# A change to a kernel

A Trainium2 kernel in raw Bass. Each change is traced through the code before it is run; then its result is given, and at the end why.

## The inputs

From the reference program:

~~~python
kernel_name = 'mk_adj_preln_d1_adj_r2_2fc3c0'
_drawn_inputs = setup_inputs
def setup_inputs(seed: int=0):
    np.random.seed(seed)
    _w = jnp.asarray
    def _rec_inputs():
        import jax
        import jax.numpy as jnp
        _gk = jax.random.key(seed)
        x = -0.0005146 + 1 * jax.random.normal(jax.random.fold_in(_gk, 1), (8, 1024, 128), jnp.float32)
        _w = (1.0 + jnp.arange(1024, dtype=jnp.float32)) ** (-0.5)
        _w = _w / _w.mean()
        _pij = jnp.clip(0.0078125 * _w[:, None] * _w[None, :], 0.0, 1.0)
        _a = jax.random.uniform(jax.random.fold_in(_gk, 2), (8, 1024, 1024)) < _pij
        adj = _a.astype(jnp.int32)
        return (x, adj)
    x, adj = _rec_inputs()
    def _L0_gnn_setup():
        import jax, jax.numpy as jnp
        import numpy as np
        B, N, C, OUT, S = (4, 1024, 128, 128, 25)
        DENSITY = 0.008
        key = jax.random.key(seed)
        kA, kX, kW = jax.random.split(key, 3)
        A = jax.random.bernoulli(kA, DENSITY, (B, N, N)).astype(jnp.int32)
        X = jax.random.normal(kX, (B, N, C), dtype=jnp.float32)
        W = jax.random.normal(kW, (2 * C, OUT), dtype=jnp.float32) * np.float32(1.0 / np.sqrt(2 * C))
        b = jnp.zeros((OUT,), dtype=jnp.float32)
        return {'A': A, 'X': X, 'W': W, 'b': b}
    _L0_gnn_all = _L0_gnn_setup()
    _L0_gnn_in = {k: v for k, v in _L0_gnn_all.items() if k in ('W', 'b')}
    del _L0_gnn_all
    return {'x': x, 'adj': adj, 'L0_gnn_W': _L0_gnn_in['W'], 'L0_gnn_b': _L0_gnn_in['b']}
def setup_inputs(seed=0):
    import zlib
    import numpy as np
    out = dict(_drawn_inputs(seed))
    spreads = {'L0_gnn_b': (0.0, 0.1)}
    factors = {}
    for name, (base, spread) in spreads.items():
        noise = np.random.default_rng([zlib.crc32(name.encode()), seed]).standard_normal(out[name].shape)
        drawn = base * np.exp(spread * noise) if base else spread * noise
        out[name] = jnp.asarray(drawn.astype(out[name].dtype))
    for name, factor in factors.items():
        out[name] = (out[name] * factor).astype(out[name].dtype)
    return out
~~~

## The kernel

This version passes the check below.

~~~python
from contextlib import ExitStack, nullcontext
import concourse.bass as bass
from concourse import mybir
F32 = mybir.dt.float32
BF16 = mybir.dt.bfloat16
I32 = mybir.dt.int32
ALU = mybir.AluOpType
ACT = mybir.ActivationFunctionType
AX = mybir.AxisListType
def gnn_layer(nc, x, adj, w, bias, out):
    P = 128
    NBATCH, N, C = x.shape
    OUT = w.shape[1]
    Q = N // P
    TILES = N // P
    SAMPLES = 25
    EPS = 1e-5
    PARTS = 3
    MARK = 128.0
    MIN_LEVELS = 3
    KVALS = 32
    SLOTS = 4
    PAIRS = NBATCH // 2
    LAST = PAIRS - 1
    N_CONSTS = 11
    x_v = x.rearrange("b (p q) c -> b p (q c)", q=Q)
    out_v = out.rearrange("b (p q) c -> b p (q c)", q=Q)
    adj_v = adj.rearrange("b (t p) j -> b t p j", p=P)
    ctx = ExitStack()
    with ctx:
        def sb(name, shape, dt):
            return ctx.enter_context(nc.sbuf_tensor(name, shape, dt))
        def ps(name, shape, dt):
            return ctx.enter_context(nc.psum_tensor(name, shape, dt))
        def sem(name):
            return ctx.enter_context(nc.semaphore(name))
        ident_b = sb("ident_b", [P, P], BF16)
        ident_f = sb("ident_f", [P, P], F32)
        rank_w = sb("rank_w", [P, P], BF16)
        ones_row = sb("ones_row", [P, N], BF16)
        level_val = sb("level_val", [P, KVALS], F32)
        half = sb("half", [P, Q], F32)
        w_sb = sb("w_sb", [P, 2, OUT], F32)
        bias_row = sb("bias_row", [1, OUT], F32)
        ones_f = sb("ones_f", [1, P], F32)
        adj_in = sb("adj_in", [P, SLOTS, N], I32)
        sign = sb("sign", [P, 2, N], BF16)
        mask = sb("mask", [P, 2, TILES, N], BF16)
        degree = sb("degree", [P, 2, TILES], F32)
        degree_all = sb("degree_all", [P, 2, TILES], F32)
        degree_int = sb("degree_int", [P, 2, TILES], I32)
        prefix = sb("prefix", [P, N], BF16)
        mask_t = sb("mask_t", [P, 2, Q, P], BF16)
        rank = sb("rank", [P, 2, TILES, Q * P], BF16)
        count_max = sb("count_max", [P, 2, TILES], F32)
        count_all = sb("count_all", [P, 2, TILES], F32)
        levels_int = sb("levels_int", [P, 2, TILES], I32)
        x_in = sb("x_in", [P, 2, Q, C], F32)
        x_skip = sb("x_skip", [P, 2, Q, C], F32)
        trash = sb("trash", [P, Q, C], BF16)
        neg_mean = sb("neg_mean", [P, Q], F32)
        sq_sum = sb("sq_sum", [P, Q], F32)
        var_eps = sb("var_eps", [P, Q], F32)
        rstd = sb("rstd", [P, Q], F32)
        h_norm = sb("h_norm", [P, Q, C], F32)
        h = sb("h", [P, 2, Q, C], F32)
        h_parts = sb("h_parts", [P, 2, PARTS, Q, C], BF16)
        h_rest = sb("h_rest", [P, Q, C], F32)
        h_t = sb("h_t", [P, 2, Q, P], F32)
        onehot = sb("onehot", [P, 2, Q, P], BF16)
        level_top = sb("level_top", [P, 2, P], F32)
        agg = sb("agg", [P, 2, N], F32)
        relu = sb("relu", [P, Q, OUT], F32)
        y = sb("y", [P, 2, Q, OUT], F32)
        gathered = ps("gathered", [P, 2, Q, P], F32)
        mask_tp = ps("mask_tp", [P, Q, P], BF16)
        rank_ps = ps("rank_ps", [P, Q, P], F32)
        misc = ps("misc", [P, 512], F32)
        counts = misc[:, 0:TILES * Q].rearrange("p (t q) -> p t q", q=Q)
        def projection():
            return misc[:, P:P + OUT]
        s_passed = {e: sem("passed_" + e) for e in ("SP", "Activation", "Pool", "DVE", "PE")}
        s_consts = sem("consts")
        s_weights = sem("weights")
        s_x = [sem(f"x_loaded{k}") for k in range(2)]
        s_skip = [sem(f"x_skip_loaded{k}") for k in range(2)]
        s_adj = [sem(f"adj_loaded{k}") for k in range(SLOTS)]
        s_stored = [sem(f"stored{k}") for k in range(2)]
        s_signed = sem("signed")
        s_masked = sem("masked")
        s_deg_all = sem("degree_all_done")
        s_deg_int = sem("degree_int_done")
        s_capped = sem("capped")
        s_transposed = sem("mask_transposed")
        s_mask_t = sem("mask_t_copied")
        s_ranked = sem("ranked")
        s_counted = sem("counted")
        s_rank_sb = sem("rank_copied")
        s_cmax = sem("count_max_done")
        s_call = sem("count_all_done")
        s_levels = sem("levels_known")
        s_mean = sem("neg_mean_done")
        s_sq = sem("sq_sum_done")
        s_var = sem("var_done")
        s_rstd = sem("rstd_done")
        s_norm = sem("h_norm_done")
        s_h = sem("h_done")
        s_hi = sem("h_hi_done")
        s_rest = sem("h_rest_done")
        s_mid = sem("h_mid_done")
        s_lo = sem("h_lo_done")
        s_h_tp = sem("h_transposed")
        s_h_t = sem("h_t_copied")
        s_onehot = sem("onehot_ready")
        s_gathered = sem("level_gathered")
        s_top = sem("level_top_done")
        s_agg = sem("agg_ready")
        s_proj = sem("projected")
        s_relu = sem("relu_done")
        s_y = sem("y_ready")
        block = ctx.enter_context(nc.Block())
        def number(pair, par):
            return 2 * pair + par
        def following(pair, par):
            return (pair, 1) if par == 0 else (pair + 1, 0)
        def previous(pair, par):
            return (pair, 0) if par == 1 else (pair - 1, 1)
        def where(eng, cond):
            return nullcontext() if cond is True else eng.If(cond)
        def earlier(n):
            return n if type(n) is int else n & 0xFFFF
        def wait_alone(eng, semaphore, value):
            eng.wait_ge(semaphore, value)
            if type(value) is not int:
                eng.sem_inc(s_passed[eng.engine.name], 1)
        def has_next(pair, par):
            return True if par == 0 else pair < LAST
        def has_second_next(pair, par):
            return pair < LAST
        def has_previous(pair, par):
            return True if par == 1 else pair > 0
        @block.sync
        def _(sp):
            def existing(b):
                return b if type(b) is int else nc.s_assert_within(
                    b, 0, NBATCH - 1, skip_runtime_bounds_check_because="the loop's branches bound it")
            def load_x(pair, par):
                sp.dma_start(x_in[:, par, :, :].rearrange("p q c -> p (q c)"),
                             x_v[existing(number(pair, par))]).then_inc(s_x[par], 16)
            def load_tile(b, t):
                sp.dma_start(adj_in[:, t % SLOTS, :], adj_v[existing(b), t]).then_inc(s_adj[t % SLOTS], 16)
            for t in range(SLOTS):
                load_tile(0, t)
            load_x(0, 0)
            sp.dma_start(w_sb[:, :, :], w.rearrange("(g p) o -> p g o", p=P)).then_inc(s_weights, 16)
            sp.dma_start(bias_row[:, :], bias.rearrange("(a o) -> a o", a=1)).then_inc(s_weights, 16)
            load_x(0, 1)
            for u in range(SLOTS, 2 * TILES):
                sp.wait_ge(s_signed, u - SLOTS + 1)
                load_tile(u // TILES, u % TILES)
            with sp.Fori(0, PAIRS) as pair:
                for par in range(2):
                    b = number(pair, par)
                    with where(sp, pair > 0):
                        wait_alone(sp, s_y, earlier(b - 1))
                    sp.dma_start(x_skip[:, par, :, :].rearrange("p q c -> p (q c)"),
                                 x_v[b]).then_inc(s_skip[par], 16)
                    with where(sp, has_second_next(pair, par)):
                        wait_alone(sp, s_norm, b + 1)
                        load_x(pair + 1, par)
                        for t in range(TILES):
                            wait_alone(sp, s_signed, TILES * (b + 2) + t - SLOTS + 1)
                            load_tile(b + 2, t)
                    with where(sp, has_previous(pair, par)):
                        sp.wait_ge(s_y, earlier(b))
                        sp.dma_start(out_v[existing(b - 1)], y[:, 1 - par, :, :].rearrange("p q c -> p (q c)")
                                     ).then_inc(s_stored[1 - par], 16)
            sp.wait_ge(s_y, NBATCH)
            sp.dma_start(out_v[NBATCH - 1], y[:, 1, :, :].rearrange("p q c -> p (q c)")).then_inc(s_stored[1], 16)
            for par in range(2):
                sp.wait_ge(s_stored[par], 16 * PAIRS)
        @block.scalar
        def _(act):
            def mask_tile(pair, par, t):
                act.wait_ge(s_adj[t % SLOTS], 16 * (TILES // SLOTS * number(pair, par) + t // SLOTS + 1))
                nc.scalar.activation(sign[:, t % 2, :], adj_in[:, t % SLOTS, :], ACT.Sign).then_inc(s_signed, 1)
                act.wait_ge(s_signed, TILES * number(pair, par) + t + 1)
                nc.scalar.activation(mask[:, par, t, :], sign[:, t % 2, :], ACT.Square,
                                     accum_out=degree[:, par, t:t + 1]).then_inc(s_masked, 1)
            def mask_t_copy(b, t, first=False):
                u = TILES * b + t
                if not first:
                    act.wait_ge(s_counted, u - 1)
                act.wait_ge(s_transposed, u + 1)
                nc.scalar.activation(mask_t[:, t % 2, :, :], mask_tp[:, :, :], ACT.Copy).then_inc(s_mask_t, 1)
            def rank_copy(b, par, t):
                act.wait_ge(s_ranked, TILES * b + t + 1)
                nc.scalar.activation(rank[:, par, t, :], rank_ps[:, :, :].rearrange("p q n -> p (q n)"),
                                     ACT.Copy).then_inc(s_rank_sb, 1)
            def norm_stats(pair, par):
                act.wait_ge(s_x[par], 16 * (pair + 1))
                for q in range(Q):
                    last = nc.scalar.activation(trash[:, q, :], x_in[:, par, q, :], ACT.Copy, scale=-1.0 / C,
                                                accum_out=neg_mean[:, q:q + 1])
                last.then_inc(s_mean, 1)
                act.wait_ge(s_mean, number(pair, par) + 1)
                for q in range(Q):
                    last = nc.scalar.activation(trash[:, q, :], x_in[:, par, q, :], ACT.Square,
                                                bias=neg_mean[:, q:q + 1], accum_out=sq_sum[:, q:q + 1])
                last.then_inc(s_sq, 1)
            def h_and_hi(b, par):
                act.wait_ge(s_norm, b + 1)
                nc.scalar.activation(h[:, par, :, :], h_norm[:, :, :], ACT.Relu).then_inc(s_h, 1)
                act.wait_ge(s_h, b + 1)
                nc.scalar.activation(h_parts[:, par, 0, :, :], h[:, par, :, :], ACT.Copy).then_inc(s_hi, 1)
            def h_mid(b, par):
                act.wait_ge(s_rest, b + 1)
                nc.scalar.activation(h_parts[:, par, 1, :, :], h_rest[:, :, :], ACT.Copy).then_inc(s_mid, 1)
            def relu_copy(b, s):
                act.wait_ge(s_proj, earlier(TILES * b + s + 1))
                nc.scalar.activation(relu[:, s, :], projection(), ACT.Relu).then_inc(s_relu, 1)
            for t in range(TILES):
                mask_tile(0, 0, t)
            norm_stats(0, 0)
            for t in range(TILES):
                mask_t_copy(0, t, first=t < 2)
                if t >= 1:
                    rank_copy(0, 0, t - 1)
                if t == 2:
                    h_and_hi(0, 0)
                if t == 5:
                    h_mid(0, 0)
            rank_copy(0, 0, TILES - 1)
            for t in range(TILES):
                mask_tile(0, 1, t)
            with act.Fori(0, PAIRS) as pair:
                for par in range(2):
                    b = number(pair, par)
                    act.wait_ge(s_h_tp, b + 1)
                    nc.scalar.activation(h_t[:, par, :, :], rank_ps[:, :, :], ACT.Copy).then_inc(s_h_t, 1)
                    with where(act, has_next(pair, par)):
                        norm_stats(*following(pair, par))
                    with where(act, has_previous(pair, par)):
                        wait_alone(act, s_agg, earlier(b))
                    for s in range(TILES):
                        with where(act, has_next(pair, par)):
                            mask_t_copy(b + 1, s)
                        with where(act, has_second_next(pair, par)):
                            mask_tile(pair + 1, par, s)
                        with where(act, has_next(pair, par)):
                            rank_copy(b + 1, 1 - par, s)
                            if s == 2:
                                h_and_hi(b + 1, 1 - par)
                            if s == 5:
                                h_mid(b + 1, 1 - par)
                        if s == 0:
                            with where(act, pair > 0):
                                wait_alone(act, s_y, earlier(b - 1))
                        with where(act, has_previous(pair, par)):
                            relu_copy(b - 1, s)
            act.wait_ge(s_y, NBATCH - 1)
            for s in range(TILES):
                relu_copy(NBATCH - 1, s)
        @block.gpsimd
        def _(pool):
            nc.gpsimd.memset(ident_b[:, :], 0.0).then_inc(s_consts, 1)
            nc.gpsimd.memset(ident_f[:, :], 0.0).then_inc(s_consts, 1)
            nc.gpsimd.memset(rank_w[:, :], 1.0).then_inc(s_consts, 1)
            nc.gpsimd.memset(ones_row[:, :], 1.0).then_inc(s_consts, 1)
            nc.gpsimd.memset(ones_f[:, :], 1.0).then_inc(s_consts, 1)
            nc.gpsimd.memset(half[:, :], -0.5).then_inc(s_consts, 1)
            nc.gpsimd.iota(level_val[:, :], pattern=[[1, KVALS]], base=int(MARK), channel_multiplier=0,
                           allow_small_or_imprecise_dtypes=True).then_inc(s_consts, 1)
            wait_alone(pool, s_consts, 7)
            for m in (ident_b, ident_f):
                nc.gpsimd.affine_select(out=m[:, :], in_=m[:, :], compare_op=ALU.not_equal, fill=1.0, base=0,
                                        pattern=[[-1, P]], channel_multiplier=1).then_inc(s_consts, 1)
            nc.gpsimd.affine_select(out=rank_w[:, :], in_=rank_w[:, :], compare_op=ALU.is_gt, fill=0.0, base=0,
                                    pattern=[[1, P]], channel_multiplier=-1).then_inc(s_consts, 1)
            wait_alone(pool, s_consts, 10)
            nc.gpsimd.affine_select(out=rank_w[:, :], in_=rank_w[:, :], compare_op=ALU.not_equal, fill=MARK,
                                    base=0, pattern=[[1, P]], channel_multiplier=-1).then_inc(s_consts, 1)
            all_max = bass.bass_isa.ReduceOp.max
            def degrees(b, par):
                wait_alone(pool, s_masked, TILES * b + TILES)
                nc.gpsimd.partition_all_reduce(degree_all[:, par, :], degree[:, par, :], P, all_max
                                               ).then_inc(s_deg_all, 1)
                wait_alone(pool, s_deg_all, b + 1)
                nc.gpsimd.tensor_copy(degree_int[:, par, :], degree_all[:, par, :]).then_inc(s_deg_int, 1)
            def levels(b, par):
                wait_alone(pool, s_cmax, b + 1)
                nc.gpsimd.partition_all_reduce(count_all[:, par, :], count_max[:, par, :], P, all_max
                                               ).then_inc(s_call, 1)
                wait_alone(pool, s_call, b + 1)
                nc.gpsimd.tensor_copy(levels_int[:, par, :], count_all[:, par, :]).then_inc(s_levels, 1)
            def normalise(b, par):
                wait_alone(pool, s_sq, b + 1)
                nc.gpsimd.tensor_scalar(var_eps[:, :], sq_sum[:, :], 1.0 / C, EPS, ALU.mult, ALU.add
                                        ).then_inc(s_var, 1)
                wait_alone(pool, s_var, b + 1)
                nc.gpsimd.tensor_tensor(rstd[:, :], var_eps[:, :], half[:, :], ALU.pow).then_inc(s_rstd, 1)
                wait_alone(pool, s_rstd, b + 1)
                for q in range(Q):
                    last = nc.gpsimd.tensor_scalar(h_norm[:, q, :], x_in[:, par, q, :], neg_mean[:, q:q + 1],
                                                   rstd[:, q:q + 1], ALU.add, ALU.mult)
                last.then_inc(s_norm, 1)
            def split(b, par):
                wait_alone(pool, s_hi, b + 1)
                nc.gpsimd.tensor_tensor(h_rest[:, :, :], h[:, par, :, :], h_parts[:, par, 0, :, :],
                                        ALU.subtract).then_inc(s_rest, 1)
                wait_alone(pool, s_mid, b + 1)
                nc.gpsimd.tensor_tensor(h_parts[:, par, 2, :, :], h_rest[:, :, :], h_parts[:, par, 1, :, :],
                                        ALU.subtract).then_inc(s_lo, 1)
            def add_skip(pair, par):
                wait_alone(pool, s_relu, earlier(TILES * number(pair, par) + TILES))
                wait_alone(pool, s_skip[par], earlier(16 * (pair + 1)))
                nc.gpsimd.tensor_tensor(y[:, par, :, :], relu[:, :, :], x_skip[:, par, :, :], ALU.add
                                        ).then_inc(s_y, 1)
            degrees(0, 0)
            normalise(0, 0)
            split(0, 0)
            levels(0, 0)
            degrees(1, 1)
            with pool.Fori(0, PAIRS) as pair:
                for par in range(2):
                    b = number(pair, par)
                    with where(pool, has_next(pair, par)):
                        normalise(b + 1, 1 - par)
                        split(b + 1, 1 - par)
                    with where(pool, has_previous(pair, par)):
                        before, _ = previous(pair, par)
                        with where(pool, before > 0):
                            wait_alone(pool, s_stored[1 - par], earlier(16 * before))
                        add_skip(*previous(pair, par))
                    with where(pool, has_next(pair, par)):
                        levels(b + 1, 1 - par)
                    with where(pool, has_second_next(pair, par)):
                        degrees(b + 2, par)
            wait_alone(pool, s_stored[1], 16 * (PAIRS - 1))
            add_skip(PAIRS - 1, 1)
        def load_counts(engine, counts_int, least, most):
            return nc.values_load_multi_w_load_instructions(
                counts_int, engines=[engine.engine], min_val=least, max_val=most,
                skip_runtime_bounds_check_because="a row has at most N neighbours")[1]
        @block.vector
        def _(dve):
            level = dve.alloc_register("levels_folded")
            dve.reg_mov(level, 0)
            def cap(b, par):
                wait_alone(dve, s_deg_int, b + 1)
                largest = load_counts(nc.vector, degree_int[0:1, par, :], 0, N)
                for t in range(TILES):
                    with dve.If(largest[t] > SAMPLES):
                        nc.vector.tensor_tensor_scan(prefix[:, :], ones_row[:, :], mask[:, par, t, :], 0.0,
                                                     ALU.mult, ALU.add)
                        dve.drain()
                        nc.vector.scalar_tensor_tensor(mask[:, par, t, :], prefix[:, :], float(SAMPLES),
                                                       mask[:, par, t, :], ALU.is_le, ALU.mult)
                        dve.drain()
            def make_onehot(par, t, k, buf):
                nc.vector.tensor_scalar(onehot[:, bass.ds(buf, 1), :, :].rearrange("p a q n -> p (a q n)"),
                                        rank[:, par, t, :], level_val[:, bass.ds(k, 1)], None,
                                        ALU.is_equal).then_inc(s_onehot, 1)
            def fold_level(par, t, ahead):
                now = dve.snap(level)
                buf = dve.snap(now % 2)
                dve.wait_ge(s_gathered, now + 1)
                nc.vector.tensor_reduce(level_top[:, bass.ds(buf, 1), :].rearrange("p a n -> p (a n)"),
                                        gathered[:, bass.ds(buf, 1), :, :].rearrange("p a q n -> p (a n) q"),
                                        AX.X, ALU.max).then_inc(s_top, 1)
                if ahead is not None:
                    make_onehot(par, *ahead, buf)
                dve.wait_ge(s_top, now + 1)
                here = agg[:, par, P * t:P * (t + 1)]
                last = nc.vector.tensor_tensor(here, here,
                                               level_top[:, bass.ds(buf, 1), :].rearrange("p a n -> p (a n)"),
                                               ALU.max)
                dve.reg_add(level, level, 1)
                return last
            def count_maxima(b, par):
                dve.wait_ge(s_counted, TILES * b + TILES)
                nc.vector.tensor_reduce(count_max[:, par, :], counts, AX.X, ALU.max)
                dve.drain()
                nc.vector.tensor_scalar(count_max[:, par, :], count_max[:, par, :], float(MIN_LEVELS), None,
                                        ALU.max).then_inc(s_cmax, 1)
            dve.wait_ge(s_consts, N_CONSTS)
            cap(0, 0)
            nc.vector.memset(agg[:, 0, :], 0.0).then_inc(s_capped, 1)
            count_maxima(0, 0)
            with dve.Fori(0, PAIRS) as pair:
                for par in range(2):
                    b = number(pair, par)
                    with where(dve, has_next(pair, par)):
                        cap(b + 1, 1 - par)
                    with where(dve, pair > 0):
                        wait_alone(dve, s_proj, earlier(TILES * (b - 1)))
                    nc.vector.memset(agg[:, par, :], 0.0).then_inc(s_capped, 1)
                    wait_alone(dve, s_rank_sb, TILES * b + TILES)
                    wait_alone(dve, s_levels, b + 1)
                    n_levels = list(load_counts(nc.vector, levels_int[0:1, par, :], MIN_LEVELS, SAMPLES))
                    odd = dve.snap(sum(n_levels[1:], n_levels[0]) % 2)
                    n_levels[-1] = dve.snap(n_levels[-1] + odd)
                    make_onehot(par, 0, 0, 0)
                    make_onehot(par, 0, 1, 1)
                    wait_alone(dve, s_capped, b + 2)
                    for t in range(TILES):
                        with dve.Fori(0, n_levels[t] - 2) as k:
                            fold_level(par, t, (t, k + 2))
                        for k in range(2):
                            last = fold_level(par, t, (t + 1, k) if t + 1 < TILES else None)
                    last.then_inc(s_agg, 1)
                    with where(dve, has_next(pair, par)):
                        with where(dve, has_previous(pair, par)):
                            wait_alone(dve, s_relu, earlier(TILES * b))
                        count_maxima(b + 1, 1 - par)
        @block.tensor
        def _(pe):
            level = pe.alloc_register("levels_gathered")
            pe.reg_mov(level, 0)
            def transpose_tile(b, par, t, first=False):
                if not first:
                    pe.wait_ge(s_mask_t, TILES * b + t)
                for q in range(Q):
                    last = nc.tensor.transpose(mask_tp[:, q, :], mask[:, par, t, q:N:Q], ident_b[:, :])
                last.then_inc(s_transposed, 1)
            def rank_tile(b, t):
                u = TILES * b + t
                pe.wait_ge(s_mask_t, u + 1)
                for g in range(2):
                    last = nc.tensor.matmul(rank_ps[:, g * Q // 2:(g + 1) * Q // 2, :], rank_w[:, :],
                                            mask_t[:, t % 2, g * Q // 2:(g + 1) * Q // 2, :], start=True, stop=True)
                last.then_inc(s_ranked, 1)
                for q in range(Q):
                    last = nc.tensor.matmul(counts[:, t, q:q + 1], mask_t[:, t % 2, q, :], ones_row[:, 0:1],
                                            start=True, stop=True)
                last.then_inc(s_counted, 1)
            def project(b, par, s):
                o = projection()
                nc.tensor.matmul(o, ones_f[:, :], bias_row[:, :], start=True, stop=False)
                nc.tensor.matmul(o, h_t[:, par, s, :], w_sb[:, 0, :], start=False, stop=False)
                nc.tensor.matmul(o, agg[:, par, s:N:Q], w_sb[:, 1, :], start=False, stop=True).then_inc(s_proj, 1)
            def gather_level(par, buf, now):
                pe.wait_ge(s_onehot, now + buf + 1)
                for q in range(Q):
                    for part in range(PARTS):
                        last = nc.tensor.matmul(gathered[:, buf, q, :], h_parts[:, par, part, q, :],
                                                onehot[:, buf, q, :], start=(part == 0), stop=(part == PARTS - 1))
                last.then_inc(s_gathered, 1)
            pe.wait_ge(s_consts, N_CONSTS)
            pe.wait_ge(s_capped, 1)
            for t in range(TILES):
                transpose_tile(0, 0, t, first=t == 0)
                if t >= 1:
                    if t >= 2:
                        pe.wait_ge(s_rank_sb, t - 1)
                    rank_tile(0, t - 1)
            pe.wait_ge(s_rank_sb, TILES - 1)
            rank_tile(0, TILES - 1)
            pe.wait_ge(s_weights, 32)
            with pe.Fori(0, PAIRS) as pair:
                for par in range(2):
                    b = number(pair, par)
                    pe.wait_ge(s_h, b + 1)
                    pe.wait_ge(s_rank_sb, TILES * b + TILES)
                    for q in range(Q):
                        last = nc.tensor.transpose(rank_ps[:, q, :], h[:, par, q, :], ident_f[:, :])
                    last.then_inc(s_h_tp, 1)
                    with where(pe, has_next(pair, par)):
                        wait_alone(pe, s_capped, b + 2)
                    wait_alone(pe, s_lo, b + 1)
                    wait_alone(pe, s_levels, b + 1)
                    n_levels = load_counts(nc.tensor, levels_int[0:1, par, :], MIN_LEVELS, SAMPLES)
                    n_pairs = pe.snap((sum(n_levels[1:], n_levels[0]) + 1) // 2)
                    for s in range(TILES):
                        with where(pe, has_next(pair, par)):
                            transpose_tile(b + 1, 1 - par, s)
                        with pe.Fori(n_pairs * s // TILES, n_pairs * (s + 1) // TILES):
                            now = pe.snap(level)
                            for buf in range(2):
                                gather_level(par, buf, now)
                            pe.reg_add(level, level, 2)
                        with where(pe, pair > 0 if s == 0 else has_previous(pair, par)):
                            wait_alone(pe, s_relu, earlier(TILES * (b - 1) + s))
                        if s == 0:
                            wait_alone(pe, s_cmax, b + 1)
                        with where(pe, has_next(pair, par)):
                            if s == 0:
                                pe.wait_ge(s_h_t, b + 1)
                            else:
                                pe.wait_ge(s_rank_sb, TILES * (b + 1) + s)
                            rank_tile(b + 1, s)
                        with where(pe, has_previous(pair, par)):
                            if s == 0:
                                pe.wait_ge(s_agg, earlier(b))
                            project(b - 1, 1 - par, s)
            pe.wait_ge(s_agg, NBATCH)
            pe.wait_ge(s_h_t, NBATCH)
            for s in range(TILES):
                pe.wait_ge(s_relu, TILES * (NBATCH - 1) + s)
                project(NBATCH - 1, 1, s)
def kernel(x, adj, L0_gnn_W, L0_gnn_b):
    import numpy as np
    import concourse.bacc as bacc
    from concourse import mybir
    from concourse.bass_utils import run_bass_kernel_spmd
    nc = bacc.Bacc("TRN2", target_bir_lowering=False, num_devices=1)
    arrays, args = {}, []
    for name, a in (("x", x), ("adj", adj), ("w", L0_gnn_W), ("bias", L0_gnn_b)):
        a = np.ascontiguousarray(a)
        arrays[name] = a
        args.append(nc.dram_tensor(name, a.shape, mybir.dt.from_np(a.dtype), kind="ExternalInput").ap())
    args.append(nc.dram_tensor("out", arrays["x"].shape, mybir.dt.float32, kind="ExternalOutput").ap())
    gnn_layer(nc, *args)
    result = run_bass_kernel_spmd(nc, [arrays], core_ids=[0])
    return result.results[0]["out"]
~~~

## The check

Each version is built for the chip and then run in the instruction-level simulator with its race detector on. The run must end, and the outputs must be finite and agree with the reference within bounds. A version can fail by a data race, a semaphore race, a deadlock, NaN or inf, wrong values, a read of memory that it has not written, or a refusal by the build. The simulator fills memory that was never written with NaN and refuses most reads of bytes that still belong to an earlier tile.

## Change 1, to the kernel above

~~~diff
--- before.py
+++ after.py
@@ -17,7 +17,8 @@
     EPS = 1e-5
     PARTS = 3
     MARK = 128.0
-    MIN_LEVELS = 3
+    MIN_LEVELS = 4
+    TOPS = 4
     KVALS = 32
     SLOTS = 4
     PAIRS = NBATCH // 2
@@ -68,7 +69,7 @@
         h_rest = sb("h_rest", [P, Q, C], F32)
         h_t = sb("h_t", [P, 2, Q, P], F32)
         onehot = sb("onehot", [P, 2, Q, P], BF16)
-        level_top = sb("level_top", [P, 2, P], F32)
+        level_top = sb("level_top", [P, TOPS, P], F32)
         agg = sb("agg", [P, 2, N], F32)
         relu = sb("relu", [P, Q, OUT], F32)
         y = sb("y", [P, 2, Q, OUT], F32)
@@ -113,7 +114,6 @@
         s_h_t = sem("h_t_copied")
         s_onehot = sem("onehot_ready")
         s_gathered = sem("level_gathered")
-        s_top = sem("level_top_done")
         s_agg = sem("agg_ready")
         s_proj = sem("projected")
         s_relu = sem("relu_done")
@@ -358,25 +358,32 @@
                                                        mask[:, par, t, :], ALU.is_le, ALU.mult)
                         dve.drain()
             def make_onehot(par, t, k, buf):
+                key = MARK + k if type(k) is int else level_val[:, bass.ds(k, 1)]
                 nc.vector.tensor_scalar(onehot[:, bass.ds(buf, 1), :, :].rearrange("p a q n -> p (a q n)"),
-                                        rank[:, par, t, :], level_val[:, bass.ds(k, 1)], None,
-                                        ALU.is_equal).then_inc(s_onehot, 1)
-            def fold_level(par, t, ahead):
+                                        rank[:, par, t, :], key, None, ALU.is_equal).then_inc(s_onehot, 1)
+            def tile_agg(par, t):
+                return agg[:, par, P * t:P * (t + 1)]
+            def level_top_of(k):
+                return level_top[:, bass.ds(k, 1), :].rearrange("p a n -> p (a n)")
+            def fold_level(par, t, ahead, first=False, pending=None):
                 now = dve.snap(level)
                 buf = dve.snap(now % 2)
+                top = dve.snap(now % TOPS)
+                top_before = dve.snap((now + TOPS - 1) % TOPS)
                 dve.wait_ge(s_gathered, now + 1)
-                nc.vector.tensor_reduce(level_top[:, bass.ds(buf, 1), :].rearrange("p a n -> p (a n)"),
+                nc.vector.tensor_reduce(tile_agg(par, t) if first else level_top_of(top),
                                         gathered[:, bass.ds(buf, 1), :, :].rearrange("p a q n -> p (a n) q"),
-                                        AX.X, ALU.max).then_inc(s_top, 1)
+                                        AX.X, ALU.max)
+                if pending is not None:
+                    if ahead is None:
+                        dve.drain()
+                    else:
+                        dve.wait_ge(s_onehot, now + 2)
+                    nc.vector.tensor_tensor(tile_agg(par, pending), tile_agg(par, pending),
+                                            level_top_of(top_before), ALU.max)
                 if ahead is not None:
                     make_onehot(par, *ahead, buf)
-                dve.wait_ge(s_top, now + 1)
-                here = agg[:, par, P * t:P * (t + 1)]
-                last = nc.vector.tensor_tensor(here, here,
-                                               level_top[:, bass.ds(buf, 1), :].rearrange("p a n -> p (a n)"),
-                                               ALU.max)
                 dve.reg_add(level, level, 1)
-                return last
             def count_maxima(b, par):
                 dve.wait_ge(s_counted, TILES * b + TILES)
                 nc.vector.tensor_reduce(count_max[:, par, :], counts, AX.X, ALU.max)
@@ -385,7 +392,7 @@
                                         ALU.max).then_inc(s_cmax, 1)
             dve.wait_ge(s_consts, N_CONSTS)
             cap(0, 0)
-            nc.vector.memset(agg[:, 0, :], 0.0).then_inc(s_capped, 1)
+            dve.drain().then_inc(s_capped, 1)
             count_maxima(0, 0)
             with dve.Fori(0, PAIRS) as pair:
                 for par in range(2):
@@ -394,7 +401,7 @@
                         cap(b + 1, 1 - par)
                     with where(dve, pair > 0):
                         wait_alone(dve, s_proj, earlier(TILES * (b - 1)))
-                    nc.vector.memset(agg[:, par, :], 0.0).then_inc(s_capped, 1)
+                    dve.drain().then_inc(s_capped, 1)
                     wait_alone(dve, s_rank_sb, TILES * b + TILES)
                     wait_alone(dve, s_levels, b + 1)
                     n_levels = list(load_counts(nc.vector, levels_int[0:1, par, :], MIN_LEVELS, SAMPLES))
@@ -402,13 +409,17 @@
                     n_levels[-1] = dve.snap(n_levels[-1] + odd)
                     make_onehot(par, 0, 0, 0)
                     make_onehot(par, 0, 1, 1)
-                    wait_alone(dve, s_capped, b + 2)
                     for t in range(TILES):
-                        with dve.Fori(0, n_levels[t] - 2) as k:
-                            fold_level(par, t, (t, k + 2))
+                        fold_level(par, t, (t, 2), first=True, pending=t - 1 if t else None)
+                        fold_level(par, t, (t, 3))
+                        with dve.If(n_levels[t] > MIN_LEVELS):
+                            with dve.Fori(4, n_levels[t]) as k:
+                                fold_level(par, t, (t, k), pending=t)
                         for k in range(2):
-                            last = fold_level(par, t, (t + 1, k) if t + 1 < TILES else None)
-                    last.then_inc(s_agg, 1)
+                            fold_level(par, t, (t + 1, k) if t + 1 < TILES else None, pending=t)
+                    dve.drain()
+                    last = tile_agg(par, TILES - 1)
+                    nc.vector.tensor_tensor(last, last, level_top_of(dve.snap((dve.snap(level) + (TOPS - 1)) % TOPS)), ALU.max).then_inc(s_agg, 1)
                     with where(dve, has_next(pair, par)):
                         with where(dve, has_previous(pair, par)):
                             wait_alone(dve, s_relu, earlier(TILES * b))
~~~

### Trace

1. The hunks, in order.
 - `MIN_LEVELS` goes from 3 to 4, and `TOPS = 4` is new.
 - `level_top` grows from two to four slots of 128 fp32 (1 KiB more per partition).
 - Semaphore `s_top` is removed.
 - `make_onehot` uses an immediate `MARK + k` when k is a Python int.
 - `fold_level` may reduce straight into `agg`, and it delays the merge of a level by one fold, into `pending`. Its ordering becomes `wait_ge(s_onehot, now + 2)` or a drain.
 - Both `agg` memsets become `dve.drain().then_inc(s_capped, 1)`.
 - DVE's own `wait_alone(dve, s_capped, b + 2)` goes.
 - The tile loop is peeled: two folds, a guarded loop from 4, two folds. A drain and a final merge carry `s_agg`.

2. Level counts. `count_maxima` now clamps to at least 4, so each `levels_int` lies in 4..25, and both `load_counts` calls use the same bounds. For n=4 a tile runs folds 0 and 1, skips the `If`, then runs the last two: 4 folds. For n=7, k takes 4, 5, 6: 2+3+2 = 7. For n=25, 2+21+2 = 25. The last tile may get one more for parity, 26, with k up to 25, inside `KVALS` = 32. PE takes `(sum+1)//2` pairs, which matches the padded total. The smallest is 16 pairs, so each of its eight loops has at least two trips.

3. One-hots. Levels 0 and 1 of tile 0 are made before the loop. Fold 0 of a tile makes 2, fold 1 makes 3, the loop makes 4 to n-1, and the last two folds make 0 and 1 of the next tile. Each level is made once. The buffer comes from `now % 2`. The total per batch is even, so every batch starts on buffer 0, as the literal buffers 0 and 1 require. For the immediate, `level_val` is an iota from 128, so entry k is 128+k, equal to `MARK + k`; an fp32 immediate holds it exactly.

4. Can DVE block on its own `s_onehot` wait? At the start of a batch with level L, L+2 one-hots have been issued. Fold `now` adds one after its wait, so before the wait of fold `now` exactly now+2 are issued. With L=0, fold 2 waits for 4: two initial, plus those of folds 0 and 1. In the next batch, say L=40, fold 42 waits for 44, and 44 are issued. In the last tile, the final two folds have `ahead is None` and take the drain, so no unreachable value is asked for. The count cannot exceed now+2 at that point either, and all increments come from one engine. No hang arises here.

5. Is `level_top` visible when merged? Fold 1 reduces into slot 1, then issues `make_onehot`, which increments. Fold 2 reduces into slot 2, waits for 4, and merges `top_before` = (2+3)%4 = 1. The incrementing one-hot follows the reduce on DVE's queue, which the Trainium skill's PSUM page calls strict FIFO, with engine-attached increments firing at completion. The skill's VectorE page warns that a bare same-engine read-after-write is unsafe and asks for a semaphore. Here the wait names the instruction right after the writer, so the reduce has retired.

6. Accumulator chain. Fold 0 writes `agg` tile t directly, and fold 1 does not touch it. Fold 2's merge reads it after fold 1's one-hot has completed. A merge in fold k precedes that fold's `make_onehot`, and fold k+1 waits for that one-hot before its own merge. Across tiles, fold 0 of tile t merges tile t-1's last level, after the wait that covers fold n-1's one-hot `(t, 1)`. In the last tile the sequence is reduce, drain, merge; reduce, drain, merge; drain, final merge. Each drain empties the pipe before a dependent read. Every dependent pair has a wait or a drain between.

7. Final slot. After the last `reg_add`, `level` is the last now plus 1, so `(level + 3) % 4` is the last now % 4, the slot just written. The first tile passes `pending=None`, so no unwritten slot is read there. Fold 0 leaves its own slot unwritten, but fold 1 has no pending, so that slot is never merged.

8. Overwrites. Slot now % 4 was last merged in fold now-3, several waits earlier. PE refills `gathered[buf]` for level now+2 after `s_onehot >= now+3`. That increment is fold now's one-hot, issued behind the reduce that reads the buffer. `onehot[buf]` is overwritten only after `s_gathered >= now+1`, when its matmuls are complete. At a batch's end, refilling needs the next batch's first one-hots, which follow the last reduces in the queue.

9. Removed memsets. Does anything read `agg` without initialisation? Fold 0's reduce writes all 128 columns of tile t, and every tile has such a fold. Values: `h` comes from Relu, so maxima are at least 0 and starting from level 0 equals max with zero. An absent level gathers 0. The old batch's `agg[par]` is read by `project(b-2)`; DVE still executes `wait_alone(dve, s_proj, earlier(TILES * (b - 1)))` for pair > 0 before the reduces.

10. `s_capped`. Increments are still one before the loop and one per batch. PE needs 1 first and b+2 later. In batch 0 the count reaches 2 after `cap(1, 1)`. The increment rides on a drain, which the skill's PSUM page names as valid for a standalone barrier, so cap's mask writes are done. DVE's removed wait protected only the memset.

11. Operand legality. The reduce reads PSUM and writes fp32 SBUF. The merge has two SBUF inputs, both starting at partition 0. `Fori(4, n)` is guarded by `If(n > 4)`, so a zero-trip loop never arises. `s_agg` rides the last write to `agg`, with earlier merges ahead of it in the queue and a drain before it.

12. Weighing. No value, count or bound is off. The riskiest new access is the delayed merge of `level_top_of(top_before)` without `s_top`. It is closed by `dve.wait_ge(s_onehot, now + 2)` and, at the tail, by `dve.drain()`. What remains is whether the race detector accepts a later DVE instruction's increment as covering the earlier reduce. The `gathered` hand-off to PE in step 8 rests on the same order. The forecast is a pass.

Verdict before the run: it passes the check (chance of passing: 88 in 100).

### Result

The version passed the check.

## Why change 1 passed

A near version failed with a data race:

~~~text
RaceCondition: Single-core race (core 0)
WRITE(level_top) without proper synchronization with prior op READ(level_top) which is DVE instruction #14, but this WRITE is only synchronized with DVE instructions through #12.
Prior Instruction I-1861 : DVE TensorTensor out=[dt.float32@agg_set:[[2048, 128], [1, 128]]] in=[dt.float32@agg_set:[[2048, 128], [1, 128]], dt.float32@level_top_set:R[DVE_tmp_1868][[256, 128], [1, 128]]] op=AluOpType.max 
Current Instruction I-1843 : DVE TensorReduce out=[dt.float32@level_top_set:R[DVE_tmp_1856][[256, 128], [1, 128]]] in=[dt.float32@gathered_set:R[DVE_tmp_1850][[2048, 128], [1, 128], [128, 8]]] op=AluOpType.max axis=AxisListType.X 
~~~

From that version to this one (the hunks that bear on the fault; one other is left out):

~~~diff
--- before.py
+++ after.py
@@ -19,4 +19,5 @@
     MARK = 128.0
     MIN_LEVELS = 4
+    TOPS = 4
     KVALS = 32
     SLOTS = 4
@@ -69,5 +70,5 @@
         h_t = sb("h_t", [P, 2, Q, P], F32)
         onehot = sb("onehot", [P, 2, Q, P], BF16)
-        level_top = sb("level_top", [P, 2, P], F32)
+        level_top = sb("level_top", [P, TOPS, P], F32)
         agg = sb("agg", [P, 2, N], F32)
         relu = sb("relu", [P, Q, OUT], F32)
@@ -363,12 +364,13 @@
             def tile_agg(par, t):
                 return agg[:, par, P * t:P * (t + 1)]
-            def level_top_of(buf):
-                return level_top[:, bass.ds(buf, 1), :].rearrange("p a n -> p (a n)")
+            def level_top_of(k):
+                return level_top[:, bass.ds(k, 1), :].rearrange("p a n -> p (a n)")
             def fold_level(par, t, ahead, first=False, pending=None):
                 now = dve.snap(level)
                 buf = dve.snap(now % 2)
-                other = dve.snap((now + 1) % 2)
+                top = dve.snap(now % TOPS)
+                top_before = dve.snap((now + TOPS - 1) % TOPS)
                 dve.wait_ge(s_gathered, now + 1)
-                nc.vector.tensor_reduce(tile_agg(par, t) if first else level_top_of(buf),
+                nc.vector.tensor_reduce(tile_agg(par, t) if first else level_top_of(top),
                                         gathered[:, bass.ds(buf, 1), :, :].rearrange("p a q n -> p (a n) q"),
                                         AX.X, ALU.max)
@@ -379,5 +381,5 @@
                         dve.wait_ge(s_onehot, now + 2)
                     nc.vector.tensor_tensor(tile_agg(par, pending), tile_agg(par, pending),
-                                            level_top_of(other), ALU.max)
+                                            level_top_of(top_before), ALU.max)
                 if ahead is not None:
                     make_onehot(par, *ahead, buf)
~~~

The easiest place to break was slot reuse in `level_top`: each merge now runs one fold late, so a slot is read later than in the passing kernel.

The near version, with two slots, failed there. The printed row step of 256 is two slots of 128. Its merge read `level_top_of(other)`, `other` being `(now + 1) % 2`. The next fold's reduce writes that same slot, with only `make_onehot` between them. That reduce follows `dve.wait_ge(s_gathered, now + 1)`. PE gathered level now after the one-hot issued in fold now-2, so the wait proves DVE complete only to there. The message agrees: read at #14, synchronized through #12, likely that one-hot, then the reduce and merge of fold now-1.

With `TOPS = 4`, slot `now % TOPS` was last merged in fold now-3. The one-hot of fold now-2 is queued after that merge, so the same `s_gathered` wait covers it. The final merge follows `level`, because its slot is no longer always 1.

The original kernel also had two slots; there `dve.wait_ge(s_top, now + 1)` in fold now-1 covered the merge of fold now-2.

The deciding rule, from the message, is that DVE queue order alone does not satisfy the race detector.

The trace in hindsight. Step 8 decided it: "Slot now % 4 was last merged in fold now-3, several waits earlier" is true, but it names none of those waits. One that closes it is `s_gathered >= now + 1`, reached through the one-hot of fold now-2. Step 12 ranked the delayed read of `top_before` as the riskiest access, while the near run broke on the overwrite of a slot whose last read no wait had covered. The result settles step 12's doubt for the simulator: a later DVE instruction's increment is accepted as covering an earlier one. It settles nothing about the chip.

To carry over. When a merge is delayed by one fold, recheck the overwrite of its slot as well as its read: find the latest instruction that the wait before the next write proves complete, and see whether the old read is queued ahead of it.
